# A change to a kernel

A Trainium2 kernel in Tile. Each change is traced through the code before it is run; then its result is given, and at the end why.

## The inputs

From the reference program:

~~~python
kernel_name = 'mk_pixart_seq_d1_seqx_r2_67aa4b'
~~~

The reference program's inputs, by name, type and shape:

~~~text
x: float32 [16, 1024, 512]
ctx_1024: float32 [16, 64, 512]
cond_1024: float32 [16, 512]
L0_xcond_Wq: float32 [512, 512]
L0_xcond_bq: float32 [512]
L0_xcond_Wkv: float32 [512, 1024]
L0_xcond_bkv: float32 [1024]
L0_xcond_Wp: float32 [512, 512]
L0_xcond_bp: float32 [512]
L0_xcond_Wss_q: float32 [512, 1024]
L0_xcond_bss_q: float32 [1024]
L0_xcond_Wss_kv: float32 [512, 1024]
L0_xcond_bss_kv: float32 [1024]
~~~

## The kernel

This version passes the check below.

~~~python
import math
from contextlib import ExitStack
import concourse.bass as bass
import concourse.tile as tile
from concourse import mybir
from concourse._compat import with_exitstack
from concourse.masks import make_identity
F32 = mybir.dt.float32
AF = mybir.ActivationFunctionType
ALU = mybir.AluOpType
AX = mybir.AxisListType
PSUM = bass.MemoryType.PSUM
P = 128
EPS = 1e-5
@with_exitstack
def cross_attention_block(
    ctx: ExitStack,
    tc: tile.TileContext,
    x: bass.AP,
    context: bass.AP,
    cond: bass.AP,
    w_q: bass.AP,
    b_q: bass.AP,
    w_kv: bass.AP,
    b_kv: bass.AP,
    w_p: bass.AP,
    b_p: bass.AP,
    w_ss_q: bass.AP,
    b_ss_q: bass.AP,
    w_ss_kv: bass.AP,
    b_ss_kv: bass.AP,
    out: bass.AP,
):
    nc = tc.nc
    B, LQ, H = x.shape
    LKV = context.shape[1]
    NH = 16
    DH = H // NH
    NC = H // P
    HPC = P // DH
    TB = 512
    NT = TB // P
    BPB = LQ // TB
    NB = B * BPB
    NJ = TB // 32
    HK = LKV // 2
    SCALE = 1.0 / math.sqrt(DH)
    assert H == 512 and 2 * LKV == P and BPB == 2 and NC == 4 and HPC == 4 and B == 16
    const = ctx.enter_context(tc.tile_pool(name="const", bufs=1))
    xpool = ctx.enter_context(tc.tile_pool(name="xpool", bufs=5))
    hpool = ctx.enter_context(tc.tile_pool(name="hpool", bufs=1))
    qpool = ctx.enter_context(tc.tile_pool(name="qpool", bufs=2))
    big = ctx.enter_context(tc.tile_pool(name="big", bufs=4))
    rpool = ctx.enter_context(tc.tile_pool(name="rpool", bufs=1))
    opool = ctx.enter_context(tc.tile_pool(name="opool", bufs=1))
    obpool = ctx.enter_context(tc.tile_pool(name="obpool", bufs=3))
    kvpool = ctx.enter_context(tc.tile_pool(name="kvpool", bufs=1))
    small = ctx.enter_context(tc.tile_pool(name="small", bufs=3))
    ps_s = ctx.enter_context(tc.tile_pool(name="ps_s", bufs=2, space=PSUM))
    ps_m = ctx.enter_context(tc.tile_pool(name="ps_m", bufs=4, space=PSUM))
    ctx.enter_context(tc.manual_schedule())
    def bank(name):
        return ps_m.tile([P, TB], F32, tag="mm", name=name)
    c_sb = const.tile([B, H], F32, name="c_sb")
    nc.sync.dma_start(c_sb, cond)
    NBR = 6 * NC
    brow = const.tile([NBR, P], F32, name="brow")
    at = 0
    for src, n in ((b_ss_q, 2 * NC), (b_ss_kv, 2 * NC), (b_q, NC), (b_kv[0:H], NC)):
        nc.sync.dma_start(brow[at : at + n, :], src.rearrange("(r f) -> r f", f=P))
        at += n
    ctx_tiles, x_tiles = {}, {}
    def load_context(b):
        t = kvpool.tile([P, H], F32, tag="ctx", name=f"ctx_{b}")
        nc.sync.dma_start(t, context[b : b + 2].rearrange("b k h -> (b k) h"))
        ctx_tiles[b] = t
    def load_x(i):
        b, s = divmod(i, BPB)
        t = xpool.tile([P, NT, H], F32, tag="x", name=f"x_{i}")
        nc.sync.dma_start(t, x[b, s * TB : (s + 1) * TB, :].rearrange("(t p) h -> p t h", p=P))
        x_tiles[i] = t
    load_context(0)
    w_ss = {}
    for name, w, eng in (("kv", w_ss_kv, nc.scalar), ("q", w_ss_q, nc.sync)):
        for j in range(2):
            t = big.tile([P, NC, H], F32, tag="big", name=f"wss_{name}_{j}")
            eng.dma_start(t, w[:, j * H : (j + 1) * H].rearrange("(c p) o -> p c o", p=P))
            w_ss[name, j] = t
    load_x(0)
    w_kv_sb = const.tile([P, NC, 2 * H], F32, name="w_kv_sb")
    nc.scalar.dma_start(w_kv_sb, w_kv.rearrange("(c p) o -> p c o", p=P))
    w_q_sb = const.tile([P, NC, H], F32, name="w_q_sb")
    nc.sync.dma_start(w_q_sb, w_q.rearrange("(c p) o -> p c o", p=P))
    load_x(1)
    b_v_sb = const.tile([P, P], F32, name="b_v_sb")
    for c in range(NC):
        nc.scalar.dma_start(
            b_v_sb[c * 32 : (c + 1) * 32, :],
            b_kv[H + c * P : H + (c + 1) * P].rearrange("(o h) -> o h", o=1).to_broadcast([32, P]),
        )
    b_p_sb = const.tile([P, H], F32, name="b_p_sb")
    nc.scalar.dma_start(b_p_sb, b_p.rearrange("(o h) -> o h", o=1).to_broadcast([P, H]))
    w_p_sb = const.tile([P, NC, H], F32, name="w_p_sb")
    nc.scalar.dma_start(w_p_sb, w_p.rearrange("(c p) o -> p c o", p=P))
    load_x(2)
    ident = const.tile([P, P], F32, name="ident")
    make_identity(nc, ident)
    eps_sb = const.tile([P, 1], F32, name="eps_sb")
    nc.vector.memset(eps_sb, EPS)
    pb = bank("pb")
    nc.tensor.transpose(pb[:, :NBR], brow, ident[:NBR, :NBR])
    bias_t = const.tile([P, NBR], F32, name="bias_t")
    nc.vector.tensor_copy(bias_t, pb[:, :NBR])
    bq_t = bias_t[:, 4 * NC : 5 * NC]
    bk_t = bias_t[:, 5 * NC : 6 * NC]
    silu = const.tile([B, H], F32, name="silu")
    nc.scalar.activation(silu, c_sb, AF.Exp, scale=-1.0)
    nc.vector.tensor_scalar_add(silu, silu, 1.0)
    nc.vector.reciprocal(silu, silu)
    nc.vector.tensor_mul(silu, silu, c_sb)
    pc = bank("pc")
    for c in range(NC):
        nc.tensor.transpose(
            pc[:, c * B : (c + 1) * B], silu[:, c * P : (c + 1) * P], ident[:B, :B]
        )
    silu_t = const.tile([P, NC, B], F32, name="silu_t")
    nc.vector.tensor_copy(silu_t.rearrange("p c b -> p (c b)"), pc[:, : NC * B])
    ss = {}
    def scale_shift(name, off):
        W = 2 * P
        pss = bank(f"pss_{name}")
        for c in range(NC):
            for p in range(4):
                nc.tensor.matmul(
                    pss[32 * p : 32 * p + B, :W],
                    lhsT=silu_t[:, c, :],
                    rhs=w_ss[name, p // 2][:, c, (p % 2) * W : (p % 2 + 1) * W],
                    start=(c == 0),
                    stop=(c == NC - 1),
                )
        rows = const.tile([P, W], F32, name=f"ssr_{name}")
        nc.vector.memset(rows, 0.0)
        for p in range(4):
            nc.vector.tensor_copy(rows[32 * p : 32 * p + B, :], pss[32 * p : 32 * p + B, :W])
        pst = bank(f"pst_{name}")
        for s in range(2):
            nc.tensor.transpose(pst[:, s * P : (s + 1) * P], rows[:, s * P : (s + 1) * P], ident)
        t = const.tile([P, 2 * NC, B], F32, name=f"ss_{name}")
        nc.vector.tensor_tensor(
            t.rearrange("f (p s) b -> f s p b", s=2),
            pst[:, : 2 * P].rearrange("f (s p b) -> f s p b", s=2, p=4)[:, :, :, :B],
            bias_t[:, off : off + 2 * NC]
            .rearrange("f (p s) -> f s p", s=2)
            .unsqueeze(3)
            .to_broadcast([P, 2, 4, B]),
            ALU.add,
        )
        nc.vector.tensor_scalar_add(t[:, :NC, :], t[:, :NC, :], 1.0)
        ss[name] = t
    def stats_rows(rows, tag):
        mv = small.tile([P, len(rows), 2], F32, tag=f"mv{tag}", name=f"mv{tag}")
        for j, r in enumerate(rows):
            bs = small.tile([P, 6], F32, tag="bs", name="bs")
            nc.vector.bn_stats(bs, r)
            nc.vector.bn_aggr(mv[:, j, :], bs)
        return mv
    def rstd_of(mv, n, tag):
        rstd = small.tile([P, 2, n], F32, tag=f"rstd{tag}", name=f"rstd{tag}")
        nc.scalar.activation(rstd[:, 0, :], mv[:, :, 1], AF.Sqrt, bias=eps_sb)
        nc.vector.reciprocal(rstd[:, 0, :], rstd[:, 0, :])
        nc.gpsimd.tensor_tensor(rstd[:, 1, :], mv[:, :, 0], rstd[:, 0, :], ALU.mult)
        nc.gpsimd.tensor_scalar(rstd[:, 1, :], rstd[:, 1, :], -1.0, None, ALU.mult)
        return rstd
    q_mv, kv_mv, q_rstd, kv_rstd = {}, {}, {}, {}
    def q_stats(i):
        q_mv[i] = stats_rows([x_tiles[i][:, t, :] for t in range(NT)], "q")
    def q_scale(i):
        q_rstd[i] = rstd_of(q_mv.pop(i), NT, "q")
    def kv_stats(b):
        kv_mv[b] = stats_rows([ctx_tiles[b]], "k")
    def kv_scale(b):
        kv_rstd[b] = rstd_of(kv_mv.pop(b), 1, "k")
    def normalise(dst, src, rstd, j):
        nc.scalar.activation(
            dst, src, AF.Identity, bias=rstd[:, 1, j : j + 1], scale=rstd[:, 0, j : j + 1]
        )
    h_tiles = {}
    def hidden(i):
        h = hpool.tile([P, NT, H], F32, tag="h", name=f"h_{i}")
        h_tiles[i] = h
    def hidden_rows(i, ts):
        for t in ts:
            normalise(h_tiles[i][:, t, :], x_tiles[i][:, t, :], q_rstd[i], t)
    def residual(i):
        for t in range(NT):
            nc.gpsimd.tensor_add(x_tiles[i][:, t, :], x_tiles[i][:, t, :], b_p_sb)
    k_tiles, v_tiles, xk_tiles, hk_tiles = {}, {}, {}, {}
    def context_hidden(b):
        hk = kvpool.tile([P, H], F32, tag="hk", name=f"hk_{b}")
        normalise(hk, ctx_tiles.pop(b), kv_rstd.pop(b), 0)
        hk_tiles[b] = hk
    def context_features(b):
        hk = hk_tiles.pop(b)
        pt = bank(f"pkt_{b}")
        for c in range(NC):
            nc.tensor.transpose(pt[:, c * P : (c + 1) * P], hk[:, c * P : (c + 1) * P], ident)
        xk = kvpool.tile([P, NC, P], F32, tag="xk", name=f"xk_{b}")
        sk = ss["kv"]
        for c in range(NC):
            for j in range(2):
                at = c * P + j * LKV
                nc.scalar.activation(
                    xk[:, c, j * LKV : (j + 1) * LKV],
                    pt[:, at : at + LKV],
                    AF.Identity,
                    scale=sk[:, c, b + j : b + j + 1],
                    bias=sk[:, NC + c, b + j : b + j + 1],
                )
        xk_tiles[b] = xk
    def keys(b):
        xk = xk_tiles[b]
        pk = bank(f"pk_{b}")
        for o in range(NC):
            for c in range(NC):
                nc.tensor.matmul(
                    pk[:, o * P : (o + 1) * P],
                    lhsT=w_kv_sb[:, c, o * P : (o + 1) * P],
                    rhs=xk[:, c, :],
                    start=(c == 0),
                    stop=(c == NC - 1),
                )
        kt = kvpool.tile([P, NC, P], F32, tag="kt", name=f"kt_{b}", bufs=2)
        nc.vector.tensor_tensor(
            kt,
            pk.rearrange("p (c k) -> p c k", c=NC),
            bk_t.unsqueeze(2).to_broadcast([P, NC, P]),
            ALU.add,
        )
        for j in range(2):
            k_tiles[b + j] = kt[:, :, j * LKV : (j + 1) * LKV]
    def values(b):
        xk = xk_tiles.pop(b)
        pv = bank(f"pv_{b}").rearrange("p (j z f) -> p j z f", j=2, z=2)
        for j in range(2):
            for z in range(2):
                at = j * LKV + z * HK
                for k in range(NC):
                    for c in range(NC):
                        nc.tensor.matmul(
                            pv[c * 32 : (c + 1) * 32, j, z, :],
                            lhsT=xk[:, k, at : at + HK],
                            rhs=w_kv_sb[:, k, H + c * P : H + (c + 1) * P],
                            start=(k == 0),
                            stop=(k == NC - 1),
                        )
        for j in range(2):
            vt = kvpool.tile([P, 2, P], F32, tag="vt", name=f"vt_{b + j}", bufs=4)
            nc.vector.tensor_tensor(
                vt, pv[:, j], b_v_sb.unsqueeze(1).to_broadcast([P, 2, P]), ALU.add
            )
            v_tiles[b + j] = vt
    xt_tiles, qt_tiles = {}, {}
    def features(i):
        b = i // BPB
        h = h_tiles.pop(i)
        sq = ss["q"]
        xt = qpool.tile([P, NC, TB], F32, tag="xt", name=f"xt_{i}", bufs=1)
        for c in range(NC):
            pt = bank(f"pxt_{i}_{c}")
            for t in range(NT):
                nc.tensor.transpose(
                    pt[:, t * P : (t + 1) * P], h[:, t, c * P : (c + 1) * P], ident
                )
            nc.scalar.activation(
                xt[:, c, :],
                pt,
                AF.Identity,
                bias=sq[:, NC + c, b : b + 1],
                scale=sq[:, c, b : b + 1],
            )
        xt_tiles[i] = xt
    def queries(i, o):
        xt = xt_tiles[i]
        if o == 0:
            qt_tiles[i] = qpool.tile([P, NC, TB], F32, tag="qt", name=f"qt_{i}")
        pq = bank(f"pq_{i}_{o}")
        for c in range(NC):
            nc.tensor.matmul(
                pq,
                lhsT=w_q_sb[:, c, o * P : (o + 1) * P],
                rhs=xt[:, c, :],
                start=(c == 0),
                stop=(c == NC - 1),
            )
        nc.scalar.activation(qt_tiles[i][:, o, :], pq, AF.Identity, bias=bq_t[:, o : o + 1])
    s_tiles, m_tiles = {}, {}
    def scores(i, z):
        kt, qt = k_tiles[i // BPB], qt_tiles[i]
        pss = [ps_s.tile([P, 2, TB], F32, tag="s", name=f"ps_{i}_{z}_{e}") for e in range(2)]
        for r in range(HPC):
            rows = slice(32 * r, 32 * r + 32)
            for c in range(NC):
                nc.tensor.matmul(
                    pss[r // 2][32 * c : 32 * c + 32, r % 2, :],
                    lhsT=kt[rows, c, z * HK : (z + 1) * HK],
                    rhs=qt[rows, c, :],
                    start=True,
                    stop=True,
                )
        if z == 0:
            m_tiles[i] = small.tile([P, 2, HPC, NJ], F32, tag="m2", name=f"m2_{i}")
        s_sb = big.tile([P, HPC, TB], F32, tag="big", name=f"s_{i}_{z}")
        for e in range(2):
            nc.vector.tensor_reduce(
                m_tiles[i][:, z, 2 * e : 2 * e + 2, :],
                pss[e].rearrange("p r (j a) -> p r j a", a=32),
                AX.X,
                ALU.max,
                apply_transpose=True,
            )
            nc.scalar.copy(s_sb[:, 2 * e : 2 * e + 2, :], pss[e])
        s_tiles[i, z] = s_sb
    def both(dst, src, op):
        nc.vector.tensor_reduce(dst, src.rearrange("p z r j -> p (r j) z"), AX.X, op)
    def spread(src, name):
        t = rpool.tile([P, HPC * TB], F32, tag="spread", name=name)
        nc.vector.transpose(t, src.unsqueeze(2).to_broadcast([P, HPC * NJ, 32]))
        return t.rearrange("p (r q) -> p r q", r=HPC)
    def shift(i):
        m = small.tile([P, HPC * NJ], F32, tag="m", name=f"m_{i}")
        both(m, m_tiles.pop(i), ALU.max)
        mb = spread(m, f"mb_{i}")
        for z in range(2):
            nc.gpsimd.tensor_tensor(s_tiles[i, z], s_tiles[i, z], mb, ALU.subtract)
    l_tiles = {}
    def weights(i, z):
        p = s_tiles[i, z]
        nc.scalar.activation(p, p, AF.Exp, scale=SCALE)
    def sums(i, z):
        if z == 0:
            l_tiles[i] = small.tile([P, 2, HPC, NJ], F32, tag="l2", name=f"l2_{i}")
        nc.vector.tensor_reduce(
            l_tiles[i][:, z],
            s_tiles[i, z].rearrange("p r (j a) -> p r j a", a=32),
            AX.X,
            ALU.add,
            apply_transpose=True,
        )
    def divide(i):
        v = small.tile([P, HPC * NJ], F32, tag="v", name=f"v_{i}")
        both(v, l_tiles.pop(i), ALU.add)
        nc.vector.reciprocal(v, v)
        vb = spread(v, f"vb_{i}")
        for z in range(2):
            nc.gpsimd.tensor_tensor(s_tiles[i, z], s_tiles[i, z], vb, ALU.mult)
    ot_tiles = {}
    def mix(i):
        vt = v_tiles[i // BPB]
        po = [ps_s.tile([P, 2, TB], F32, tag="s", name=f"po_{i}_{e}") for e in range(2)]
        for z in range(2):
            p = s_tiles.pop((i, z))
            for c in range(NC):
                rows = slice(32 * c, 32 * c + 32)
                for r in range(HPC):
                    nc.tensor.matmul(
                        po[c // 2][32 * r : 32 * r + 32, c % 2, :],
                        lhsT=vt[rows, z, 32 * r : 32 * r + 32],
                        rhs=p[rows, r, :],
                        start=(z == 0),
                        stop=(z == 1),
                    )
        ot = opool.tile([P, NC, TB], F32, tag="ot", name=f"ot_{i}")
        for e in range(2):
            nc.scalar.copy(ot[:, 2 * e : 2 * e + 2, :], po[e])
        ot_tiles[i] = ot
    def project(i, t):
        b, s = divmod(i, BPB)
        pp = bank(f"pp_{i}_{t}")
        for c in range(NC):
            nc.tensor.matmul(
                pp,
                lhsT=ot_tiles[i][:, c, t * P : (t + 1) * P],
                rhs=w_p_sb[:, c, :],
                start=(c == 0),
                stop=(c == NC - 1),
            )
        ob = obpool.tile([P, H], F32, tag="ob", name=f"ob_{i}_{t}")
        nc.vector.tensor_add(ob, pp, x_tiles[i][:, t, :])
        at_row = s * TB + t * P
        nc.sync.dma_start(out[b, at_row : at_row + P, :], ob)
        if t == NT - 1:
            x_tiles.pop(i)
    scale_shift("kv", 2 * NC)
    kv_stats(0)
    q_stats(0)
    kv_scale(0)
    q_scale(0)
    context_hidden(0)
    hidden(0)
    hidden_rows(0, range(NT))
    context_features(0)
    scale_shift("q", 0)
    features(0)
    q_stats(1)
    q_scale(1)
    keys(0)
    residual(0)
    for o in range(NC):
        queries(0, o)
    hidden(1)
    hidden_rows(1, range(NT))
    residual(1)
    features(1)
    values(0)
    q_stats(2)
    q_scale(2)
    for i in range(NB + 1):
        now, last, nxt, nxt2, nxt3 = i < NB, i > 0, i + 1 < NB, i + 2 < NB, i + 3 < NB
        kvb = i // 4 * 2 + 2
        kv = i % 4 if kvb < B else None
        if nxt3:
            load_x(i + 3)
        if kv == 0:
            load_context(kvb)
        if now:
            scores(i, 0)
        if nxt:
            queries(i + 1, 0)
        if now:
            scores(i, 1)
        if nxt:
            queries(i + 1, 1)
        if now:
            shift(i)
        if nxt2:
            hidden(i + 2)
            hidden_rows(i + 2, (0, 1))
        if last:
            mix(i - 1)
        if nxt3:
            q_stats(i + 3)
        if kv == 0:
            kv_stats(kvb)
        if nxt:
            queries(i + 1, 2)
        if now:
            weights(i, 0)
        if nxt2:
            hidden_rows(i + 2, (2, 3))
        if kv == 1:
            context_hidden(kvb)
        if now:
            sums(i, 0)
        if last:
            project(i - 1, 0)
        if now:
            weights(i, 1)
        if nxt:
            queries(i + 1, 3)
        if nxt2:
            residual(i + 2)
        if now:
            sums(i, 1)
        if nxt2:
            features(i + 2)
        if kv == 2:
            context_features(kvb)
        if now:
            divide(i)
        if last:
            project(i - 1, 1)
        if kv == 3:
            keys(kvb)
        if nxt3:
            q_scale(i + 3)
        if kv == 0:
            kv_scale(kvb)
        if last:
            project(i - 1, 2)
        if kv == 3:
            values(kvb)
        if last:
            project(i - 1, 3)
_INS = [
    "x",
    "ctx_1024",
    "cond_1024",
    "L0_xcond_Wq",
    "L0_xcond_bq",
    "L0_xcond_Wkv",
    "L0_xcond_bkv",
    "L0_xcond_Wp",
    "L0_xcond_bp",
    "L0_xcond_Wss_q",
    "L0_xcond_bss_q",
    "L0_xcond_Wss_kv",
    "L0_xcond_bss_kv",
]
_OUTS = [((16, 1024, 512), "float32")]
def kernel(**inputs):
    import numpy as _np
    import concourse.bacc as _bacc
    import concourse.tile as _tile
    from concourse import mybir as _mybir
    from concourse.bass_utils import run_bass_kernel_spmd as _run
    nc = _bacc.Bacc("TRN2", target_bir_lowering=False, num_devices=1)
    arrays, args = {}, []
    for name in _INS:
        a = _np.ascontiguousarray(inputs[name])
        arrays[f"in_{name}_dram"] = a
        args.append(nc.dram_tensor(f"in_{name}_dram", a.shape, _mybir.dt.from_np(a.dtype), kind="ExternalInput").ap())
    for i, (shape, dtype) in enumerate(_OUTS):
        dt = _mybir.dt.from_np(_np.dtype(dtype))
        args.append(nc.dram_tensor(f"out_{i}_dram", shape, dt, kind="ExternalOutput").ap())
    with _tile.TileContext(nc) as tc:
        cross_attention_block(tc, *args)
    r = _run(nc, [arrays], core_ids=[0])
    return r.results[0]["out_0_dram"]
~~~

## The check

Each version is built for the chip and then run in the instruction-level simulator with its race detector on. The run must end, and the outputs must be finite and agree with the reference within bounds. A version can fail by a data race, a semaphore race, a deadlock, NaN or inf, wrong values, a read of memory that it has not written, or a refusal by the build. The simulator fills memory that was never written with NaN and refuses most reads of bytes that still belong to an earlier tile. Tile gives a tile its slot at its first write; tiles of one tag take their slots in the order in which the code first writes them, while other ready work may be reordered; a deadlock over slots is found when the kernel is built.

## Change 1, to the kernel above

~~~diff
--- before.py
+++ after.py
@@ -47,9 +47,9 @@
     SCALE = 1.0 / math.sqrt(DH)
     assert H == 512 and 2 * LKV == P and BPB == 2 and NC == 4 and HPC == 4 and B == 16
     const = ctx.enter_context(tc.tile_pool(name="const", bufs=1))
-    xpool = ctx.enter_context(tc.tile_pool(name="xpool", bufs=5))
+    xpool = ctx.enter_context(tc.tile_pool(name="xpool", bufs=2))
     hpool = ctx.enter_context(tc.tile_pool(name="hpool", bufs=1))
-    qpool = ctx.enter_context(tc.tile_pool(name="qpool", bufs=2))
+    qpool = ctx.enter_context(tc.tile_pool(name="qpool", bufs=1))
     big = ctx.enter_context(tc.tile_pool(name="big", bufs=4))
     rpool = ctx.enter_context(tc.tile_pool(name="rpool", bufs=1))
     opool = ctx.enter_context(tc.tile_pool(name="opool", bufs=1))
@@ -69,7 +69,7 @@
     for src, n in ((b_ss_q, 2 * NC), (b_ss_kv, 2 * NC), (b_q, NC), (b_kv[0:H], NC)):
         nc.sync.dma_start(brow[at : at + n, :], src.rearrange("(r f) -> r f", f=P))
         at += n
-    ctx_tiles, x_tiles = {}, {}
+    ctx_tiles, x_tiles, r_tiles = {}, {}, {}
     def load_context(b):
         t = kvpool.tile([P, H], F32, tag="ctx", name=f"ctx_{b}")
         nc.sync.dma_start(t, context[b : b + 2].rearrange("b k h -> (b k) h"))
@@ -79,6 +79,14 @@
         t = xpool.tile([P, NT, H], F32, tag="x", name=f"x_{i}")
         nc.sync.dma_start(t, x[b, s * TB : (s + 1) * TB, :].rearrange("(t p) h -> p t h", p=P))
         x_tiles[i] = t
+    def by_group(a, i, g):
+        b, s = divmod(i, BPB)
+        return a[b, s * TB : (s + 1) * TB, :].rearrange("(t g p) h -> g t p h", t=NT, g=4)[g]
+    def load_residual(i):
+        r = xpool.tile([P, 4, H], F32, tag="r", name=f"r_{i}")
+        for g in range(4):
+            nc.sync.dma_start(r[:, g, :], by_group(x, i, g))
+        r_tiles[i] = r
     load_context(0)
     w_ss = {}
     for name, w, eng in (("kv", w_ss_kv, nc.scalar), ("q", w_ss_q, nc.sync)):
@@ -102,7 +110,6 @@
     nc.scalar.dma_start(b_p_sb, b_p.rearrange("(o h) -> o h", o=1).to_broadcast([P, H]))
     w_p_sb = const.tile([P, NC, H], F32, name="w_p_sb")
     nc.scalar.dma_start(w_p_sb, w_p.rearrange("(c p) o -> p c o", p=P))
-    load_x(2)
     ident = const.tile([P, P], F32, name="ident")
     make_identity(nc, ident)
     eps_sb = const.tile([P, 1], F32, name="eps_sb")
@@ -184,16 +191,12 @@
         nc.scalar.activation(
             dst, src, AF.Identity, bias=rstd[:, 1, j : j + 1], scale=rstd[:, 0, j : j + 1]
         )
-    h_tiles = {}
-    def hidden(i):
-        h = hpool.tile([P, NT, H], F32, tag="h", name=f"h_{i}")
-        h_tiles[i] = h
-    def hidden_rows(i, ts):
+    def hidden(i, ts):
         for t in ts:
-            normalise(h_tiles[i][:, t, :], x_tiles[i][:, t, :], q_rstd[i], t)
+            normalise(x_tiles[i][:, t, :], x_tiles[i][:, t, :], q_rstd[i], t)
     def residual(i):
-        for t in range(NT):
-            nc.gpsimd.tensor_add(x_tiles[i][:, t, :], x_tiles[i][:, t, :], b_p_sb)
+        for g in range(4):
+            nc.gpsimd.tensor_add(r_tiles[i][:, g, :], r_tiles[i][:, g, :], b_p_sb)
     k_tiles, v_tiles, xk_tiles, hk_tiles = {}, {}, {}, {}
     def context_hidden(b):
         hk = kvpool.tile([P, H], F32, tag="hk", name=f"hk_{b}")
@@ -259,40 +262,64 @@
                 vt, pv[:, j], b_v_sb.unsqueeze(1).to_broadcast([P, 2, P]), ALU.add
             )
             v_tiles[b + j] = vt
-    xt_tiles, qt_tiles = {}, {}
-    def features(i):
-        b = i // BPB
-        h = h_tiles.pop(i)
-        sq = ss["q"]
-        xt = qpool.tile([P, NC, TB], F32, tag="xt", name=f"xt_{i}", bufs=1)
+    xt_tiles, qt_tiles, wq_tiles, ht_tiles = {}, {}, {}, {}
+    bqs = const.tile([P, NC, B], F32, name="bqs")
+    def query_bias():
+        pbq = bank("pbq")
+        for o in range(NC):
+            for c in range(NC):
+                nc.tensor.matmul(
+                    pbq[:, o * B : (o + 1) * B],
+                    lhsT=w_q_sb[:, c, o * P : (o + 1) * P],
+                    rhs=ss["q"][:, NC + c, :],
+                    start=(c == 0),
+                    stop=(c == NC - 1),
+                )
+        nc.vector.tensor_tensor(
+            bqs,
+            pbq[:, : NC * B].rearrange("p (o b) -> p o b", o=NC),
+            bq_t.unsqueeze(2).to_broadcast([P, NC, B]),
+            ALU.add,
+        )
+    def query_weights(b):
+        t = qpool.tile([P, NC, H], F32, tag="wq", name=f"wq_{b}")
         for c in range(NC):
-            pt = bank(f"pxt_{i}_{c}")
-            for t in range(NT):
-                nc.tensor.transpose(
-                    pt[:, t * P : (t + 1) * P], h[:, t, c * P : (c + 1) * P], ident
+            nc.scalar.mul(t[:, c, :], w_q_sb[:, c, :], ss["q"][:, c, b : b + 1])
+        wq_tiles[b] = t
+    def turn(i, ts):
+        if ts[0] == 0:
+            ht_tiles[i] = hpool.tile([P, 4, NC, NT, 32], F32, tag="ht", name=f"ht_{i}")
+        for t in ts:
+            nc.vector.transpose(
+                ht_tiles[i][:, :, :, t, :].rearrange("p k c b -> p c k b"),
+                x_tiles[i][:, t, :].rearrange("p (c k b) -> p c k b", c=NC, k=4),
+            )
+        if ts[-1] == NT - 1:
+            x_tiles.pop(i)
+    def move(i):
+        ht = ht_tiles.pop(i)
+        xt = qpool.tile([P, 4, NC, NT * 32], F32, tag="xt", name=f"xt_{i}", bufs=2)
+        for k in range(4):
+            for g in range(4):
+                nc.sync.dma_start(
+                    xt[32 * k : 32 * k + 32, g],
+                    ht[32 * g : 32 * g + 32, k].rearrange("p c t b -> p c (t b)"),
                 )
-            nc.scalar.activation(
-                xt[:, c, :],
-                pt,
-                AF.Identity,
-                bias=sq[:, NC + c, b : b + 1],
-                scale=sq[:, c, b : b + 1],
-            )
         xt_tiles[i] = xt
     def queries(i, o):
-        xt = xt_tiles[i]
+        xt, b = xt_tiles[i], i // BPB
         if o == 0:
             qt_tiles[i] = qpool.tile([P, NC, TB], F32, tag="qt", name=f"qt_{i}")
         pq = bank(f"pq_{i}_{o}")
         for c in range(NC):
             nc.tensor.matmul(
-                pq,
-                lhsT=w_q_sb[:, c, o * P : (o + 1) * P],
-                rhs=xt[:, c, :],
+                pq.rearrange("p (g n) -> p g n", g=4),
+                lhsT=wq_tiles[b][:, c, o * P : (o + 1) * P],
+                rhs=xt[:, :, c, :],
                 start=(c == 0),
                 stop=(c == NC - 1),
             )
-        nc.scalar.activation(qt_tiles[i][:, o, :], pq, AF.Identity, bias=bq_t[:, o : o + 1])
+        nc.scalar.activation(qt_tiles[i][:, o, :], pq, AF.Identity, bias=bqs[:, o, b : b + 1])
     s_tiles, m_tiles = {}, {}
     def scores(i, z):
         kt, qt = k_tiles[i // BPB], qt_tiles[i]
@@ -373,49 +400,48 @@
         for e in range(2):
             nc.scalar.copy(ot[:, 2 * e : 2 * e + 2, :], po[e])
         ot_tiles[i] = ot
-    def project(i, t):
-        b, s = divmod(i, BPB)
-        pp = bank(f"pp_{i}_{t}")
+    def project(i, g):
+        pp = bank(f"pp_{i}_{g}")
         for c in range(NC):
             nc.tensor.matmul(
                 pp,
-                lhsT=ot_tiles[i][:, c, t * P : (t + 1) * P],
+                lhsT=ot_tiles[i][:, c, g * P : (g + 1) * P],
                 rhs=w_p_sb[:, c, :],
                 start=(c == 0),
                 stop=(c == NC - 1),
             )
-        ob = obpool.tile([P, H], F32, tag="ob", name=f"ob_{i}_{t}")
-        nc.vector.tensor_add(ob, pp, x_tiles[i][:, t, :])
-        at_row = s * TB + t * P
-        nc.sync.dma_start(out[b, at_row : at_row + P, :], ob)
-        if t == NT - 1:
-            x_tiles.pop(i)
+        ob = obpool.tile([P, H], F32, tag="ob", name=f"ob_{i}_{g}")
+        nc.vector.tensor_add(ob, pp, r_tiles[i][:, g, :])
+        nc.sync.dma_start(by_group(out, i, g), ob)
+        if g == 3:
+            r_tiles.pop(i)
     scale_shift("kv", 2 * NC)
     kv_stats(0)
     q_stats(0)
     kv_scale(0)
     q_scale(0)
     context_hidden(0)
-    hidden(0)
-    hidden_rows(0, range(NT))
+    hidden(0, range(NT))
+    turn(0, range(NT))
+    move(0)
+    load_x(2)
     context_features(0)
     scale_shift("q", 0)
-    features(0)
+    query_bias()
+    query_weights(0)
     q_stats(1)
     q_scale(1)
     keys(0)
-    residual(0)
     for o in range(NC):
         queries(0, o)
-    hidden(1)
-    hidden_rows(1, range(NT))
-    residual(1)
-    features(1)
+    hidden(1, range(NT))
+    turn(1, range(NT))
+    move(1)
     values(0)
     q_stats(2)
     q_scale(2)
-    for i in range(NB + 1):
-        now, last, nxt, nxt2, nxt3 = i < NB, i > 0, i + 1 < NB, i + 2 < NB, i + 3 < NB
+    for i in range(NB + 2):
+        now, last, nxt, nxt2, nxt3 = i < NB, 0 < i <= NB, i + 1 < NB, i + 2 < NB, i + 3 < NB
         kvb = i // 4 * 2 + 2
         kv = i % 4 if kvb < B else None
         if nxt3:
@@ -424,63 +450,63 @@
             load_context(kvb)
         if now:
             scores(i, 0)
+        if i > 1:
+            project(i - 2, 3)
+        if now:
+            scores(i, 1)
+            shift(i)
         if nxt:
             queries(i + 1, 0)
         if now:
-            scores(i, 1)
-        if nxt:
-            queries(i + 1, 1)
-        if now:
-            shift(i)
+            load_residual(i)
         if nxt2:
-            hidden(i + 2)
-            hidden_rows(i + 2, (0, 1))
+            hidden(i + 2, (0, 1))
         if last:
             mix(i - 1)
+        if nxt2:
+            hidden(i + 2, (2, 3))
+        if kv == 1:
+            context_hidden(kvb)
         if nxt3:
             q_stats(i + 3)
         if kv == 0:
             kv_stats(kvb)
+        if nxt2:
+            turn(i + 2, range(NT))
+            move(i + 2)
         if nxt:
-            queries(i + 1, 2)
+            queries(i + 1, 1)
         if now:
             weights(i, 0)
-        if nxt2:
-            hidden_rows(i + 2, (2, 3))
-        if kv == 1:
-            context_hidden(kvb)
-        if now:
             sums(i, 0)
         if last:
             project(i - 1, 0)
         if now:
             weights(i, 1)
         if nxt:
-            queries(i + 1, 3)
-        if nxt2:
-            residual(i + 2)
+            queries(i + 1, 2)
         if now:
+            residual(i)
             sums(i, 1)
-        if nxt2:
-            features(i + 2)
-        if kv == 2:
-            context_features(kvb)
-        if now:
             divide(i)
         if last:
             project(i - 1, 1)
-        if kv == 3:
-            keys(kvb)
         if nxt3:
             q_scale(i + 3)
         if kv == 0:
             kv_scale(kvb)
-        if last:
-            project(i - 1, 2)
+        if kv == 2:
+            context_features(kvb)
+        if kv == 3:
+            keys(kvb)
+        if nxt:
+            queries(i + 1, 3)
+        if nxt2 and (i + 2) % BPB == 0:
+            query_weights((i + 2) // BPB)
         if kv == 3:
             values(kvb)
         if last:
-            project(i - 1, 3)
+            project(i - 1, 2)
 _INS = [
     "x",
     "ctx_1024",
~~~

### Trace

1. The diff, in order.
- `xpool` goes to bufs=2 and `qpool` to bufs=1. Tag "x" has 2 slots, and "qt" and new "wq" have one each.
- New `by_group` and `load_residual`: tag "r" (2 slots) and a second read of DRAM `x`.
- `load_x(2)` moves after `move(0)`.
- `hidden` normalises x in place, and `residual` now adds to `r_tiles`.
- `features` is replaced by `query_bias` (tile `bqs`, one "mm" bank), `query_weights` ("wq"), `turn` ("ht", hpool, 1 slot) and `move` ("xt", 2 slots, 16 DMAs).
- `queries` reads "wq", the new xt layout and `bqs`.
- `project` goes by group g, with `by_group(out, i, g)`.
- Prologue and loop are reordered. The loop runs to NB+2, and `project(i-2, 3)` falls two trips later.

2. Slots of "x". x_0 and x_1 fill both. `load_x(2)` is written after `turn(0)`, the last reader of x_0. At i=0, `load_x(3)` takes x_1's slot, whose last reader is the prologue's `turn(1)`. In a middle trip, i=10, `load_x(13)` takes x_11's slot, and `turn(11)` stood in trip 9. The last load is x_31 at i=28, taking x_29's slot, which was turned in trip 27. No later access to a turned x tile remains: `project` and `residual` both use `r_tiles`. Two slots suffice.

3. Does in-place normalising spoil the statistics or the residual? `q_stats(i)` reads x_i one trip before `hidden(i, ...)` writes it (x_3: stats in trip 0, hidden in trip 1). For x_2, `q_stats(2)` is in the prologue. The residual comes from DRAM by `load_residual`, so it is the raw x. In the prologue `q_scale(0)` and `q_scale(1)` precede the hidden calls. In steady state rstdq has 3 slots: `q_scale(i + 3)` reuses the slot of rstd i, last read in trip i-2. This closes.

4. Slots of "r". r_i is written in trip i, added to by `residual(i)` in trip i, read by `project(i, 0..2)` in trip i+1 and by `project(i, 3)` in trip i+2. There `project(i - 2, 3)` stands before `load_residual(i)`, so r_{i-2} is finished when r_i wants its slot. Had the order been reversed, the load would have waited on a later reader; the printed order avoids it.

5. "qt" with one slot. qt_{i+1} is first written by `queries(i + 1, 0)`, now after both `scores(i, 0)` and `scores(i, 1)`, the only readers of qt_i. Its remaining columns are written in the same trip, before `scores(i + 1, 0)`. The prologue writes qt_0 only. No cycle.

6. "wq" with one slot. wq_0 serves i=0 and i=1. At i=0, `query_weights(1)` stands after `queries(1, 3)`, the last use of wq_0, and queries(2, 0) comes in trip 1. At i=28 wq_15 is written after queries(29, 3), whose b is 14. At i=30 `nxt2` is false. Closes.

7. "ht" and "xt". `turn(i + 2)` needs ht_{i+1} free, and its readers are the 16 DMAs of the previous trip. `move(i + 2)` needs xt_i free, last read by `queries(i, 3)` in trip i-1. Both waits point backwards in program order, and so does every wait on the SP queue (loads, moves, outs). No deadlock appears.

8. Layout, by indices. Token row is 128t + 32g + a; feature is 128c + 32k + j. The Trainium skill's VectorE page says the DVE transpose works on independent 32×32 blocks. Hence `turn` gives ht[32g+j, k, c, t, a] = h[token, feature]. Its output view "p k c b -> p c k b" walks c, k, b like the input view, both [128, 4, 4, 32]. Output steps are 128, 512, 1, one partition dim plus three.
`move` copies ht[32g+j, k] to xt[32k+j, g], shapes [32, 4, 128] on both sides, so xt[32k+j, g, c, 32t+a] holds feature 128c + partition. Sixteen (k, g) pairs cover 4 quadrants × 4 groups: every byte of xt is written. Partitions are stepped only in dim 0.

9. `queries`: rhs `xt[:, :, c, :]` is [128, 4, 128], and the output view of pq is [128, 4, 128], 512 fp32 in one bank. Query column is 128g + 32t + a. Attention treats each query column alone (max, sum and `spread` are per column), so the permutation carries to `ot`. `project(i, g)` takes columns 128g.., so partition 32t+a of pp is row 128t + 32g + a. `by_group` splits "(t g p)" with p = 32 and picks g, giving rows in order t, p: the same rows. r[:, g, :] has the same order. Writes to `out` are disjoint over g.

10. Is the DMA pair legal? `by_group` yields [4, 32, 512] against [128, 512] in SBUF. Element counts agree (65,536) and flat order agrees. Whether the builder demands equal shapes is not shown. The partition-stepping hazard concerns SBUF-side patterns; here the split dims are on DRAM, and the SBUF side steps partitions in dim 0 only. This remains the main doubt, with no line against it.

11. Algebra. Before: Wqᵀ(s·h + f) + bq. After: (s·Wq)ᵀh + (Wqᵀf + bq). `query_weights` multiplies row feature (partition, c) by `ss["q"][:, c, b]`, and the bias uses rows `NC + c`, as the old `features` did. `scale_shift("q", 0)` precedes both. `nc.scalar.mul` with a [128, 1] operand is a scaled copy; the ScalarE page allows per-partition scale operands.

12. `query_bias` groups share one bank. Each o group finishes its four c steps before the next starts. The PSUM page says the first matmul's flag clears bits, not data, so finished columns keep their sums. Width 4·16 = 64 columns, and all 64 are read after being written.

13. Other rotations. ot_i is read by project(i, 3) in trip i+2, before `mix(i + 1)` rewrites the sole slot. s tiles: four slots, s_{i-1} is consumed by `mix(i - 1)` after s_i is written, with s_{i-2} gone in the previous trip. `keys` and `values` stay at kv == 3, after `context_features` at kv == 2 and before scores of the next pair. vt at i=7 reuses v_0 and v_1, mixed by trip 4.

14. Ends. At i=32 `last` holds: mix(31), project(31, 0..2). At i=33 only project(31, 3) runs. kvb is 18 there, so kv is None. All four groups of all 32 blocks are stored.

15. Space. The x and qt/xt pools were 40 + 24 KiB and are now 32 + 32 KiB, plus 256 bytes for `bqs`. PSUM is unchanged: four banks in each pool. No growth worth a sum.

16. Weighing. No certain fault was found. The riskiest new access is the grouped DMA of `load_residual` and the store; its index order closes in `return a[b, s * TB : (s + 1) * TB, :].rearrange("(t g p) h -> g t p h", t=NT, g=4)[g]`, while its shape legality is left to the builder. Next is the strided transpose output, closed by the equal views in `turn`. The forecast is a pass, with a build refusal as the likeliest alternative.

Verdict before the run: it passes the check (chance of passing: 77 in 100).

### Result

The version passed the check. It also gave the right result on a Trainium2 chip.

## Why change 1 passed

A near version deadlocked:

~~~text
DeadlockException: Deadlock detected!
Tile r_2_710 (needed by I-711, InstDMACopy from kernel.py::88) is waiting for a slot of tag 'r' of pool 'xpool' (bufs=2); all of that tag's slots are held by r_0_127, r_1_551.
Tile ob_0_3_887 (needed by I-888, InstTensorTensor from kernel.py::415) is waiting for a slot of tag 'ob' of pool 'obpool' (bufs=3); all of that tag's slots are held by ob_0_0_807, ob_0_1_834, ob_0_2_853.
If the tiles on a line above must be live at the same time, raise bufs= for their tag or give some of them another tag.
  line 542, in kernel: with _tile.TileContext(nc) as tc:
~~~

From that version to this one:

~~~diff
--- before.py
+++ after.py
@@ -111,5 +111,4 @@
     w_p_sb = const.tile([P, NC, H], F32, name="w_p_sb")
     nc.scalar.dma_start(w_p_sb, w_p.rearrange("(c p) o -> p c o", p=P))
-    load_residual(0)
     ident = const.tile([P, P], F32, name="ident")
     make_identity(nc, ident)
@@ -434,5 +433,4 @@
     q_scale(1)
     keys(0)
-    residual(0)
     for o in range(NC):
         queries(0, o)
@@ -460,5 +458,6 @@
         if nxt:
             queries(i + 1, 0)
-            load_residual(i + 1)
+        if now:
+            load_residual(i)
         if nxt2:
             hidden(i + 2, (0, 1))
@@ -487,6 +486,6 @@
         if nxt:
             queries(i + 1, 2)
-            residual(i + 1)
         if now:
+            residual(i)
             sums(i, 1)
             divide(i)
~~~

The change could most easily have broken at tag "r", which has two slots. `load_residual(i)` stands in trip i, after `project(i - 2, 3)`, the last reader of r_{i-2}. For r_2, `project(0, 3)` comes earlier in trip 2. Its ob_0_3 needs the slot of ob_0_0, whose store was issued in trip 1, also before that load. Every wait points backwards.

The near version loaded r_0 in the prologue and called `load_residual(i + 1)` in trip i. In trip 1 it asked for r_2 while r_0 still had all four `project` reads ahead and r_1 held the other slot: "held by r_0_127, r_1_551". Loads and stores share `nc.sync`, so the stores of ob_0_0 to ob_0_2 likely stand behind r_2's blocked load. The message's second line fits: ob_0_3 waits, its three slots held by those tiles. Without ob_0_3, `project(0, 3)` cannot run and r_0 is never released. The message names both waits but not the queue that joins them.

The deciding rule comes from the code's order and slot counts, and the message's two waits fit it: where `tc.manual_schedule()` holds each engine to the written order, as here, a slot must not be requested ahead, on the same queue, of stores that the old holder's last reader needs done before it can run. The near version yields no program for a chip.

The trace in hindsight. Step 4 decided it: it placed `project(i - 2, 3)` before `load_residual(i)` and said a reversed order would wait on a later reader, as the near run showed for r_2. Step 7 added that loads and stores on the SP queue wait only backwards; neither step walked the three "ob" slots, the other half of the near deadlock.

Recounted and right: 32 + 32 KiB in `xpool` and `qpool`, 256 bytes for `bqs`, 65,536 elements per group. Step 10 left the shape legality of [4, 32, 512] against [128, 512] to the builder; the passing build settles it, and the chip result settles the row order there.

To carry over. Under `tc.manual_schedule()`, when a prefetch into a two-slot tag is moved, find the last reader of the tile whose slot it needs, here the tile two back; if that reader's output slot is freed only by stores on the same queue as the prefetch, the prefetch must be written after those stores, and writing it after the reader is enough where, as here, those stores are written before the reader.
